# A change to a kernel

A Trainium2 kernel in raw Bass. Each change is traced through the code before it is run; then its result is given, and at the end why.

## The inputs

The reference program's inputs, by name, type and shape:

~~~text
L0_attn_x: float32 [4, 1024, 256]
L0_attn_W0: float32 [256, 256]
L0_attn_A_init: float32 [256, 8]
L0_attn_B_init: float32 [8, 256]
L0_attn_log_lr: float32 [256]
L0_attn_Wq: float32 [256, 256]
L0_attn_Wk: float32 [256, 256]
L0_attn_Wv: float32 [256, 256]
L0_attn_Wo: float32 [256, 256]
L0_attn_Wg: float32 [256, 256]
L0_attn_ln_g: float32 [256]
L0_attn_ln_b: float32 [256]
L0_attn_ls_g: float32 [256]
L0_ffn_gate_w: float32 [16, 256]
L0_ffn_Wg: float32 [16, 512, 256]
L0_ffn_Wu: float32 [16, 512, 256]
L0_ffn_Wd: float32 [16, 256, 512]
L0_ffn_Ws_g: float32 [512, 256]
L0_ffn_Ws_u: float32 [512, 256]
L0_ffn_Ws_d: float32 [256, 512]
L1_attn_gamma: float32 [256]
L1_attn_beta: float32 [256]
L1_attn_Wq: float32 [256, 1024]
L1_attn_Wkv: float32 [256, 2048]
L1_attn_Wo: float32 [1024, 256]
L1_ffn_Wr: float32 [8, 256]
L1_ffn_br: float32 [8]
L1_ffn_Wl1: float32 [8, 256, 1024]
L1_ffn_bl1: float32 [8, 1024]
L1_ffn_Wl2: float32 [8, 512, 256]
L1_ffn_bl2: float32 [8, 256]
L1_ffn_biases_N: float32 [8]
~~~

## The kernel

This version passes the check below. Parts that the changes do not touch are left out, as marked.

~~~python
from contextlib import ExitStack
import numpy as np
import concourse.bass as bass
from concourse import mybir
F32 = mybir.dt.float32
F32R = mybir.dt.float32r
I32 = mybir.dt.int32
U32 = mybir.dt.uint32
ALU = mybir.AluOpType
ACT = mybir.ActivationFunctionType
AX = mybir.AxisListType.X
ds = bass.ds
P = 128
B, T, C = 4, 1024, 256
N = B * T
NT = N // P
KC = C // P
CH = 512
NCH = N // CH
TC = CH // P
RANK = 8
EPS = 1e-5
ONE = 1
# ... lines 24 to 26 left out
HEADS, DH = 16, 64
INNER = HEADS * DH
PAIRS = HEADS // 2
TB = T // P
# ... lines 31 to 36 left out
class Steps:
    def __init__(self, eng, sem, per_turn=None):
        self.eng, self.sem, self.per_turn = eng, sem, per_turn
# ... lines 40 to 48 left out
    def wait(self):
        at = self.base + self.k
        self.eng.wait_ge(self.sem, (at if self.turn is None else self.turn * self.per_turn + at) + ONE)
class Scope:
# ... lines 53 to 55 left out
    def sb(self, name, cols, dt=F32, rows=P):
        return self.ctx.enter_context(self.nc.sbuf_tensor(f"{self.name}_{name}", [rows, cols], dt))
    def banks(self):
        ps = self.ctx.enter_context(self.nc.psum_tensor(f"{self.name}_ps", [P, 8 * CH], F32))
        self.all_banks = ps[:, :]
        return [ps[:, i * CH:(i + 1) * CH] for i in range(8)]
    def sem(self, name, software=False):
        assert not self.started
        self.from_one.append(not software)
        self.held.append(self.nc.alloc_semaphore(f"{self.name}_{name}"))
        return self.held[-1]
    def start(self):
        self.started = True
        engines = (self.nc.gpsimd, self.nc.vector, self.nc.scalar, self.nc.tensor, self.nc.sync)
        for i, sem in enumerate(x for x, one in zip(self.held, self.from_one) if one):
# ... lines 71 to 76 left out
    def sems(self, name, n=2, software=False):
        return [self.sem(f"{name}{i}", software) for i in range(n)]
# ... lines 79 to 82 left out
class Norm:
# ... lines 84 to 103 left out
    def invert(self, dve, st):
        dve.wait_ge(self.std_ready, 1 + ONE)
        st.done(dve.reciprocal(self.rstd[:, :], self.std[:, :]))
        st.wait()
        st.done(dve.tensor_tensor(out=self.t[:, :], in0=self.var[:, :], in1=self.rstd[:, :], op=ALU.mult))
        st.wait()
        st.done(dve.tensor_tensor(out=self.t[:, :], in0=self.t[:, :], in1=self.rstd[:, :], op=ALU.mult))
        st.wait()
        st.done(dve.tensor_scalar(self.t[:, :], self.t[:, :], -0.5, 1.5, ALU.mult, ALU.add))
        st.wait()
        st.done(dve.tensor_tensor(out=self.rstd[:, :], in0=self.rstd[:, :], in1=self.t[:, :], op=ALU.mult))
        st.wait()
def normalize(nc, name, d, first):
    with ExitStack() as ctx:
# ... lines 118 to 121 left out
        ident = s.sb("ident", P)
        gate_w = s.sb("gate_w", KC * n_exp)
        gain, off = s.sb("gain", KC), s.sb("off", KC)
        nx, nh = Norm(s, "nx"), Norm(s, "nh")
        logT = s.sb("logT", N, rows=n_exp)
        xT = d.xnT if first else None
        turned = [s.sb(f"turned{u}", KC * CH) for u in range(2)]
# ... lines 129 to 132 left out
        ps = s.banks()
        consts = s.sem("consts")
# ... lines 135 to 147 left out
        with nc.Block() as block:
            @block.sync
            def _(sp):
# ... lines 151 to 184 left out
            def _(dve):
# ... lines 186 to 213 left out
                with dve.Fori(0, H) as i:
                    st.loop(i, 2 * 2 * TC)
                    for u in range(2):
                        dve.wait_ge(turned_ps[u], KC * i + ONE)
                        dve.wait_ge(stored[u], 16 * i + ONE)
                        for t in range(TC):
                            at = i * (2 * TC) + (u * TC + t)
# ... lines 221 to 225 left out
                        for t in range(TC):
                            at = i * (2 * TC) + (u * TC + t)
# ... lines 228 to 238 left out
                with dve.Fori(0, H) as i:
                    st.loop(i, 2 * TC)
                    for u in range(2):
                        dve.wait_ge(turned_ps[u], KC * H + KC * i + ONE)
                        dve.wait_ge(stored[u], 16 * H + ONE)
                        for t in range(TC):
                            at = i * (2 * TC) + (u * TC + t)
# ... lines 246 to 251 left out
            def _(pe):
# ... lines 253 to 261 left out
                with pe.Fori(0, H) as i:
                    for u in range(2):
# ... lines 264 to 266 left out
                        for c in range(KC):
                            src = turned[u][:, c * CH:(c + 1) * CH]
# ... lines 269 to 275 left out
            def _(act):
# ... lines 277 to 295 left out
                with act.Fori(0, H) as i:
                    for u in range(2):
                        if not first:
                            act.wait_ge(stored[u], 16 * H + 16 * KC * i + ONE)
                        for c in range(KC):
                            act.wait_ge(turned_ps[u], KC * H + KC * i + c + 1 + ONE)
                            dst = d.hT[:, ds(i * (2 * CH) + c * N + u * CH, CH)] if first else turned[u][:, c * CH:(c + 1) * CH]
# ... lines 303 to 305 left out
def first_layer(nc, d):
    with ExitStack() as ctx:
        s = Scope(nc, "l0", ctx)
        wq, wk, wv, wg, w0 = (s.sb(x, KC * C) for x in ("wq", "wk", "wv", "wg", "w0"))
        wo = s.sb("wo", KC * C)
# ... lines 311 to 313 left out
        pos = s.sb("pos", T)
        ones = s.sb("ones", CH)
        sg, su, sd = s.sb("sg", KC * F0), s.sb("su", KC * F0), s.sb("sd", KF * C)
        ident = s.sb("ident", P)
        row0 = s.sb("row0", 1, rows=B * E0)
# ... lines 319 to 330 left out
        ps = s.banks()
        consts, router_in = s.sem("consts"), s.sem("router_in")
# ... lines 333 to 343 left out
        N_CONST = 15
        s.start()
        with nc.Block() as block:
            @block.sync
            def _(sp):
# ... lines 349 to 367 left out
            def _(pe):
                pe.wait_ge(router_in, 32 + ONE)
                for t in range(NT):
                    b, j = t // TB, t % TB
                    at = (j * B + b) * E0
# ... lines 373 to 445 left out
            def _(act):
# ... lines 447 to 479 left out
            def _(dve):
# ... lines 481 to 505 left out
                with dve.Fori(0, HB) as i:
                    st.loop(i, 2 * (2 * 3 + 4 * KC) + KC)
                    for u in range(2):
# ... lines 509 to 512 left out
                        def pick(r):
                            st.done(dve.max(best[:, :], work[:, :]))
                            st.wait()
                            at = i * 32 + (u * 2 + r) * 8
# ... lines 517 to 560 left out
                        for j in range(2):
                            dve.wait_ge(o_ps, 2 * g + j + 1 + ONE)
                            half = xr[u][:, j * 2 * C:(j + 1) * 2 * C]
# ... lines 564 to 574 left out
def experts(nc, d):
    with ExitStack() as ctx:
        s = Scope(nc, "ex", ctx)
        wg, wu, wd = ([s.sb(f"{n}{u}", w) for u in range(2)] for n, w in (("wg", KC * F0), ("wu", KC * F0), ("wd", KF * C)))
        ident = s.sb("ident", P)
# ... lines 580 to 585 left out
        ps = s.banks()
        consts, picked, go, added = s.sem("consts"), s.sem("picked"), s.sem("go"), s.sem("added")
        w_in, gathered, scattered = s.sems("w_in"), s.sems("gathered", software=True), s.sems("scattered", software=True)
        t_ps, xt_done, ffn_ps, gel_done, hid_done, dn_ps, eo_done = (s.sem(x) for x in ("t_ps", "xt_done", "ffn_ps", "gel_done", "hid_done", "dn_ps", "eo_done"))
        HE = E0 // 2
        s.start()
        with nc.Block() as block:
            @block.sync
            def _(sp):
                sp.dma_start(ident[:, :], d.ident).then_inc(consts, 16)
                def load(e, u):
                    sp.dma_start(wg[u][:, :], d.w["eg"][ds(e * P, P), :]).then_inc(w_in[u], 16)
                    sp.dma_start(wu[u][:, :], d.w["eu"][ds(e * P, P), :]).then_inc(w_in[u], 16)
                    sp.dma_start(wd[u][:, :], d.w["ed"][ds(e * P, P), :]).then_inc(w_in[u], 16)
# ... lines 600 to 607 left out
            def _(pool):
                by_expert = d.slot_row[:, :].rearrange("p (b e) -> p b e", b=B)
                def gather(i, u):
                    if not isinstance(i, int):
                        pool.wait_ge(scattered[u], 16 * B * i)
                    pool.tensor_copy(rows[u][:, :].unsqueeze(2), by_expert[:, :, ds(i * 2 + u, 1)]).then_inc(picked, 1)
                    pool.wait_ge(picked, i * 2 + u + 1 + ONE)
                    pool.wait_ge(t_ps, KC * 2 * i + ONE)
                    pool.sem_inc(go, 1)
                    for b in range(B):
                        pool.indirect_dma_start(out=xg[u][:, b * C:(b + 1) * C], out_offset=None, in_=d.xn["n0"],
                                                in_offset=bass.IndirectOffsetOnAxis(ap=rows[u][:, b:b + 1], axis=0)).then_inc(gathered[u], 16)
                def scatter(i, u):
# ... lines 621 to 623 left out
                    pool.sem_inc(added, 1)
# ... lines 625 to 640 left out
            def _(pe):
# ... lines 642 to 649 left out
                def expert(i, u, follow):
                    e = i * 2 + u
                    pe.wait_ge(xt_done, KC * (e + 1) + ONE)
                    pe.wait_ge(w_in[u], 48 * (i + 1) + ONE)
# ... lines 654 to 668 left out
                pe.wait_ge(consts, 16 + ONE)
# ... lines 670 to 676 left out
            def _(act):
                def turned(e, u):
                    for c in range(KC):
                        act.wait_ge(t_ps, KC * e + c + 1 + ONE)
                        act.activation(xT[u][c][:, :], ps[c], ACT.Copy).then_inc(xt_done, 1)
# ... lines 682 to 694 left out
            def _(dve):
                with dve.Fori(0, HE) as i:
                    for u in range(2):
                        e = i * 2 + u
                        for f in range(KF):
                            dve.wait_ge(gel_done, KF * e + f + 1 + ONE)
                            dve.tensor_tensor(out=hid[f][:, :], in0=gel[f % 2][:, :], in1=ps[3 + 2 * (f % 2)], op=ALU.mult).then_inc(hid_done, 1)
                        dve.wait_ge(added, e + ONE)
                        for b in range(B):
                            if b % 2 == 0:
                                dve.wait_ge(dn_ps, 2 * e + b // 2 + 1 + ONE)
                            dve.tensor_scalar(eo[u][:, b * C:(b + 1) * C], ps[6 + b // 2][:, (b % 2) * C:(b % 2 + 1) * C],
                                              d.slot_w[:, ds(b * E0 + e, 1)], None, ALU.mult).then_inc(eo_done, 1)
RING = 3
UNITS = 2 * TB
LAG = 4
# ... lines 711 to 759 stand in the diff
        s = Scope(nc, "at", ctx)
        h = s.sb("h", KC * T)
        w = [s.sb(f"w{u}", KC * QKV) for u in range(2)]
# ... lines 763 to 795 stand in the diff
        def run(eng, act_on, end=lambda b: None):
            act_on(FIRST_PLAN[0], -1, -1, 1)
            with eng.Fori(0, B - 1) as b:
                with eng.Fori(0, PAIRS // 2) as i:
                    for u in range(2):
                        act_on(BOTH[0], b * PAIRS + (i * 2 + u), i * 2 + u, u)
                end(b)
            it = (B - 1) * PAIRS
            with eng.Fori(0, PAIRS // 2 - 1) as i:
                for u in range(2):
                    act_on(BOTH[0], i * 2 + (it + u), i * 2 + u, u)
            act_on(BOTH[0], it + PAIRS - 2, PAIRS - 2, 0)
            act_on(LAST[0], it + PAIRS - 1, PAIRS - 1, 1)
            end(B - 1)
        def ring_uses(plan, it):
# ... lines 811 to 832 stand in the diff
                            sp.wait_ge(qkv_read, (b * PAIRS + (i * 2 + u + 1)) * TB + ONE)
                            sp.dma_start(w[u][:, :], d.w["qkv"][ds(i * (2 * P) + (2 + u) * P, P), :]).then_inc(w_in[u], 16)
# ... lines 835 to 848 stand in the diff
                sp.wait_ge(slots_zeroed, 16 * ZERO_PARTS + ONE)
# ... lines 850 to 919 stand in the diff
                                last = pe.matmul(ring[bank][:, t * C:(t + 1) * C], oT[:, (2 * n + t) * P:(2 * n + t + 1) * P],
                                                 wo[:, ds(pr * C, C)] if not isinstance(pr, int) else wo[:, pr * C:(pr + 1) * C],
                                                 start=True, stop=True)
                            last.then_inc(full[bank], 1)
# ... lines 924 to 969 stand in the diff
                            act.activation(oT[:, n * QW:(n + 1) * QW], ps[6][:, 0:QW], ACT.Copy).then_inc(o_done, 1)
                run(act, act_on)
            @block.gpsimd
# ... lines 973 to 997 stand in the diff
                    for x in range(RING):
                        if isinstance(b, int):
                            dve.wait_ge(read[x], (B * PAIRS - 1) * R_PAIR + R_FIRST + used(LAST[1], x) + ONE)
                        else:
                            dve.wait_ge(read[x], (b + 1) * (PAIRS * R_PAIR) + R_FIRST + ONE)
                    dve.wait_ge(slots_zeroed, 16 * ZERO_PARTS + ONE)
                    dve.wait_ge(y_out, b * 16 + ONE)
                    dve.tensor_copy(y_stage[:, :], y[:, :]).then_inc(y_staged, 1)
                    dve.wait_ge(y_staged, b + 1 + ONE)
                    dve.memset(y[:, :], 0.0).then_inc(y_zero, 1)
                    dve.wait_ge(y_zero, b + 2 + ONE)
# ... lines 1009 to 1036 stand in the diff
                                              in0=ring[bank][:, 0:4 * DH].rearrange("p (m e c) -> p m e c", m=2, e=2),
                                              in1=cos[:, n * 2 * DH:(n + 1) * 2 * DH].rearrange("p (m c) -> p m c", m=2).unsqueeze(2).to_broadcast([P, 2, 2, DH]),
                                              op=ALU.mult)
                            dve.tensor_tensor(out=t2[n % 2][:, :].rearrange("p (m h c) -> p m h c", m=4, h=2),
                                              in0=ring[bank][:, 0:4 * DH].rearrange("p (m h c) -> p m h c", m=4, h=2)[:, :, ::-1, :],
                                              in1=sin[:, n * 4 * DH:(n + 1) * 4 * DH].rearrange("p (m h c) -> p m h c", m=4, h=2),
                                              op=ALU.mult).then_inc(qkv_read, 1)
# ... lines 1044 to 1050 stand in the diff
                            dve.wait_ge(full[bank], r + use // RING + 1 + ONE)
                            part_y = y[:, n * 2 * C:(n + 1) * 2 * C]
                            dve.tensor_tensor(out=part_y, in0=part_y, in1=ring[bank], op=ALU.add).then_inc(read[bank], 1)
                dve.wait_ge(y_zero, 1 + ONE)
                run(dve, act_on, end)
def route(nc, d):
    with ExitStack() as ctx:
        s = Scope(nc, "rt", ctx)
        W = NT * E1
        ident, before, ones = s.sb("ident", P), s.sb("before", P), s.sb("ones", P)
        logT = s.sb("logT", N, rows=E1)
        br, bias, rank = s.sb("br", E1), s.sb("bias", E1), s.sb("rank", E1)
# ... lines 1063 to 1073 left out
        ps = s.banks()
        consts, log_in, xn_in = s.sem("consts"), s.sem("log_in"), s.sem("xn_in")
        tok_ps, less_max, expd, masks, counted, steps, slots_done = (s.sem(x) for x in (
            "tok_ps", "less_max", "expd", "masks", "counted", "steps", "slots_done"))
        sent = s.sem("sent", software=True)
# ... lines 1079 to 1085 left out
        with nc.Block() as block:
            @block.sync
            def _(sp):
                sp.dma_start(logT[:, :], d.logT["n1"]).then_inc(log_in, 16)
                for dst, src in ((ident, d.ident), (before, d.before), (br, d.w["br"]), (bias, d.w["bias"]), (rank, d.rank), (tile_no, d.tile_no)):
                    sp.dma_start(dst[:, :], src).then_inc(consts, 16)
                sp.dma_start(tiles(xn[:, :], NT), d.xn["n1"].rearrange("(t p) c -> p t c", p=P)).then_inc(xn_in, 16)
                for dst, src in ((d.moe_ident, d.ident), (d.moe_w1, d.w["w1"]), (d.moe_w2, d.w["w2"]), (d.moe_b1, d.w["bl1"]), (d.moe_b2, d.w["bl2"])):
                    sp.dma_start(dst[:, :], src).then_inc(d.moe_in, 16)
            @block.gpsimd
            def _(pool):
# ... lines 1097 to 1104 left out
            def _(pe):
                pe.wait_ge(log_in, 16 + ONE)
                pe.wait_ge(consts, 16 * 6 + ONE)
# ... lines 1108 to 1112 left out
                pe.matmul(ps[2][:, 0:W], ones[:, :], both[:, :], start=True, stop=True).then_inc(counted, 1)
            @block.scalar
            def _(act):
                act.wait_ge(less_max, 1 + ONE)
                act.activation(w[:, :], w[:, :], ACT.Exp).then_inc(expd, 1)
            @block.vector
            def _(dve):
# ... lines 1120 to 1124 left out
                dve.wait_ge(consts, 16 * 6 + ONE)
# ... lines 1126 to 1129 left out
                dve.tensor_tensor(out=te(w), in0=te(sc), in1=bcast(top[:, :], E1), op=ALU.subtract).then_inc(less_max, 1)
# ... lines 1131 to 1178 left out
def moe(nc, d):
    with ExitStack() as ctx:
        s = Scope(nc, "moe", ctx)
        w1, w2, b1, b2, ident, consts = d.moe_w1, d.moe_w2, d.moe_b1, d.moe_b2, d.moe_ident, d.moe_in
# ... lines 1183 to 1187 left out
        ps = s.banks()
        x_in, y_out = s.sems("x_in"), s.sems("y_out")
        xt_ps, xt_done, a_ps, b_ps, a_read, silu_done, b_read, hid_done, ht_ps, ht_done, y_ps, y_done = (s.sem(x) for x in (
# ... lines 1191 to 1203 left out
        with nc.Block() as block:
            @block.sync
            def _(sp):
# ... lines 1207 to 1223 left out
            def _(pe):
# ... lines 1225 to 1231 left out
                def step(j, u, first, last_one):
                    e = expert_of(pe, j)
                    e_before = None if first else expert_of(pe, j - 1)
                    def half(o, bank, signal):
# ... lines 1236 to 1269 left out
            def _(act):
# ... lines 1271 to 1288 left out
            def _(dve):
# ... lines 1290 to 1295 left out
                def step(j, u, first, last):
                    e = expert_of(dve, j)
                    dve.wait_ge(a_ps, j + 1 + ONE)
                    dve.tensor_tensor(out=gate[u][:, :], in0=ps[2 * u], in1=b1[:, ds(e * (2 * H1), H1)], op=ALU.add).then_inc(a_read, 1)
                    dve.wait_ge(b_ps, j + 1 + ONE)
                    dve.tensor_tensor(out=up[u][:, :], in0=ps[2 * u + 1], in1=b1[:, ds(e * (2 * H1) + H1, H1)], op=ALU.add).then_inc(b_read, 1)
# ... lines 1302 to 1309 left out
def combine(nc, d):
    with ExitStack() as ctx:
# ... lines 1312 to 1314 left out
        loaded, z_done, th_done, out_done, stored = (s.sems(x) for x in ("loaded", "z_done", "th_done", "out_done", "stored"))
        gathered = s.sems("gathered", software=True)
        steps = s.sem("steps")
        s.start()
        with nc.Block() as block:
            @block.gpsimd
            def _(pool):
                for g in range(NCH):
# ... lines 1323 to 1325 left out
                    for t in range(TC):
                        for k in range(TOP):
                            at = k * NT + g * TC + t
                            pool.indirect_dma_start(out=y[u][k][:, t * C:(t + 1) * C], out_offset=None, in_=d.yd,
                                                    in_offset=bass.IndirectOffsetOnAxis(ap=d.tok_slot[:, at:at + 1], axis=0)).then_inc(gathered[u], 16)
            @block.sync
            def _(sp):
# ... lines 1333 to 1343 left out
            def _(act):
# ... lines 1345 to 1349 left out
            def _(dve):
# ... lines 1351 to 1376 left out
def build(nc, d):
    def scratch(name, shape):
        return nc.dram_tensor(name, shape, F32, kind="Internal").ap()
# ... lines 1380 to 1382 left out
    d.hT1 = scratch("hT1_cols", [C, N])
# ... lines 1384 to 1395 left out
    with ExitStack() as kept:
# ... lines 1397 to 1399 left out
        with ExitStack() as weights:
# ... lines 1401 to 1403 left out
            d.moe_in = k.sem("loaded")
# ... lines 1405 to 1408 left out
def kernel(**inputs):
# ... lines 1410 to 1415 left out
        return np.concatenate([cols(m) for m in a], 1)
# ... lines 1417 to 1428 left out
        "br": every(f1["br"]), "bias": every(f1["biases_N"]),
    }
    three = (a1["Wq"], a1["Wkv"][:, :INNER], a1["Wkv"][:, INNER:])
    w["qkv"] = np.concatenate([cols(np.concatenate([m[:, p * 2 * DH:(p + 1) * 2 * DH] for m in three], 1)) for p in range(PAIRS)])
    freq = (1.0 / 10000.0 ** (np.arange(0, DH, 2, dtype=np.float32) / DH)).astype(np.float32)
    angle = (np.arange(T, dtype=np.float32)[:, None] * freq[None]).astype(np.float64)
    def rotary(lo, hi, heads):
        head = np.concatenate([lo, hi], 1)
        return each([np.concatenate([head * SCALE] * heads + [head] * heads, 1)[t * P:(t + 1) * P] for t in range(TB)]).astype(np.float32)
    tables = {
        "ident": np.eye(P, dtype=np.float32),
# ... lines 1440 to 1446 stand in the diff
    }
    nc = bacc.Bacc("TRN2", target_bir_lowering=False, num_devices=1)
    arrays = {}
    def given(name, a):
        arrays["in_" + name] = a = np.ascontiguousarray(a)
        return nc.dram_tensor("in_" + name, list(a.shape), mybir.dt.from_np(a.dtype), kind="ExternalInput").ap()
    d = Arrays()
    d.x = given("x", a0["x"].reshape(N, C))
    d.w = {n: given("w_" + n, a) for n, a in w.items()}
    d.gate_w = {"n0": given("gate_w", cols(f0["gate_w"].T)), "n1": given("Wr", cols(f1["Wr"].T))}
# ... lines 1457 to 1463 stand in the diff
    r = run_bass_kernel_spmd(nc, [arrays], core_ids=[0])
    return r.results[0]["out"].reshape(B, T, C)
~~~

## The check

Each version is built for the chip and then run in the instruction-level simulator with its race detector on. The run must end, and the outputs must be finite and agree with the reference within bounds. A version can fail by a data race, a semaphore race, a deadlock, NaN or inf, wrong values, a read of memory that it has not written, or a refusal by the build. The simulator fills memory that was never written with NaN and refuses most reads of bytes that still belong to an earlier tile.

## Change 1, to the kernel above

~~~diff
--- before.py
+++ after.py
@@ -711,49 +711,50 @@
 QW = 2 * P
 BF16 = mybir.dt.bfloat16
 def pair_plan(now, follow):
-    plan, x = [], 0
+    plan = []
     def add(*event):
         plan.append(event)
-    def turned_operands(count):
-        nonlocal x
-        for _ in range(count if follow else 0):
-            add("X", x)
-            x += 1
     if now:
-        for n in range(LAG, UNITS + LAG):
-            if follow and n - LAG < TB:
-                add("A", n - LAG)
-            add("T", n - LAG)
-            if n < UNITS:
-                add("S", n)
-            elif follow and n < UNITS + 2:
-                add("N", n - UNITS)
-            if (n - LAG) // 2 >= 4:
-                add("U", n - LAG)
-            more = 2 if 10 <= n < 16 else 0
-            turned_operands(more // 2)
-            if n % 4 == 0 and n > 4:
-                add("V", n // 4 - 2)
-            if n % 4 == 3 and n > 7:
-                add("W", n // 4 - 2)
-            turned_operands(more // 2)
-        if follow:
-            add("N", 2)
-        add("V", 3)
-        if follow:
-            add("N", 3)
-        add("W", 3)
+        for t in range(TB):
+            if t + 1 < TB:
+                add("R", t + 1)
+            elif follow:
+                add("Q", 0)
+            if follow:
+                add("A", t)
+            for j in range((t + 2) // 2):
+                add("T", (t, j))
+            if t + 2 < TB:
+                add("S", t + 2)
+            elif follow:
+                add("N", t + 2 - TB)
+            if t < 2:
+                add("Y", t)
+            if t in (4, 5) and follow:
+                add("X", t - 4)
+            if t + 2 < TB:
+                add("E", t + 2)
+            elif follow:
+                add("F", t + 2 - TB)
+            if t % 2 == 0 and t >= 2:
+                add("W", t // 2 - 1)
+            if t % 2 == 1:
+                add("V", t // 2)
+        add("W", TB // 2 - 1)
     else:
         for n in range(TB):
             add("A", n)
-        turned_operands(12)
-        for n in range(LAG):
-            add("N", n)
-    assert x == (12 if follow else 0)
-    out, ring = [], 0 if now else 1
+            if n in (4, 5):
+                add("X", n - 4)
+        add("N", 0)
+        add("F", 0)
+        add("N", 1)
+        add("F", 1)
+        add("Q", 0)
+    out, ring = [], 0 if now else 2
     for kind, n in plan:
         out.append((kind, n, ring))
-        ring += kind in "TUXWA"
+        ring += kind in "TXYWA"
     return out, ring
 def attention(nc, d):
     with ExitStack() as ctx:
@@ -763,33 +764,33 @@
         wo = s.sb("wo", PAIRS * C)
         cos, sin = s.sb("cos", TB * 2 * DH), s.sb("sin", TB * 4 * DH)
         ident = s.sb("ident", P)
-        ident_b, mask_b = s.sb("ident_b", P, BF16), s.sb("mask_b", P, BF16)
-        mask = s.sb("mask", P)
-        t1, t2, rot = ([s.sb(f"{n}{j}", 4 * DH) for j in range(2)] for n in ("t1", "t2", "rot"))
-        parts = s.sb("parts", TB * 12 * DH)
-        qT = [[s.sb(f"qT{u}{e}", T, F32R) for e in range(2)] for u in range(2)]
-        kT = [[[s.sb(f"kT{u}{e}{o}", T, F32R) for o in range(2)] for e in range(2)] for u in range(2)]
+        ident2, mask2 = s.sb("ident2", 2 * P), s.sb("mask2", 2 * P)
+        ident_b, mask_b = s.sb("ident_b", 2 * P, BF16), s.sb("mask_b", 2 * P, BF16)
+        t1, t2 = ([s.sb(f"{n}{j}", 4 * DH) for j in range(2)] for n in ("t1", "t2"))
+        rot = s.sb("rot", TB * 4 * DH)
+        qT, kT = ([s.sb(f"{n}{u}", T) for u in range(2)] for n in ("qT", "kT"))
         v = [s.sb(f"v{u}", TB * 2 * DH) for u in range(2)]
         p = [s.sb(f"p{j}", T) for j in range(LAG)]
-        pT = [[s.sb(f"pT{j}{e}", (j + 1) * 2 * QW) for e in range(2)] for j in range(4)]
+        pT = [s.sb(f"pT{j}", (j + 1) * 4 * QW) for j in range(4)]
         nmax, rsum = s.sb("nmax", UNITS), s.sb("rsum", UNITS)
         oT = s.sb("oT", T)
         y, y_stage = s.sb("y", TB * C), s.sb("y_stage", TB * C)
         ps = s.banks()
         ring = [ps[4], ps[5], ps[7]]
-        def scores(n):
-            at = n % 2 * 2 * CH
-            return s.all_banks[:, at:at + (n // 2 + 1) * P]
+        def scores(t, e):
+            return s.all_banks[:, e * 2 * CH:e * 2 * CH + (t + 1) * P]
         consts, bf_done = s.sem("consts"), s.sem("bf_done")
-        h_in, y_out = s.sem("h_in"), s.sem("y_out")
+        h_in, h_ready = s.sems("h_in"), s.sems("h_ready")
+        y_out = s.sem("y_out")
         w_in = s.sems("w_in")
-        qkv_read, rot_done, hi_done, lo_done = (s.sem(x) for x in ("qkv_read", "rot_done", "hi_done", "lo_done"))
+        qkv_read, rot_done = s.sem("qkv_read"), s.sem("rot_done")
         s_ps, max_done, exp_done, inv_done, norm_done = (s.sem(x) for x in ("s_ps", "max_done", "exp_done", "inv_done", "norm_done"))
         full, read = s.sems("full", RING), s.sems("read", RING)
         o_ps, o_done = s.sem("o_ps"), s.sem("o_done")
         y_staged, y_zero = s.sem("y_staged"), s.sem("y_zero")
         zeros_made, slots_zeroed = s.sem("zeros_made"), s.sem("slots_zeroed")
         ZERO_PARTS = SLOTS * C // (P * TB * C)
+        N_CONST = 7
         FIRST_PLAN, BOTH, LAST = pair_plan(False, True), pair_plan(True, True), pair_plan(True, False)
         R_FIRST, R_PAIR = FIRST_PLAN[1] // RING, BOTH[1] // RING
         assert BOTH[1] % RING == 0 and FIRST_PLAN[1] % RING == 0
@@ -811,22 +812,24 @@
             return 0 if plan is FIRST_PLAN[0] else it * R_PAIR + R_FIRST
         def used(turns, bank):
             return (turns + RING - 1 - bank) // RING
-        def part(t, m, o):
-            return parts[:, ((t * 4 + m) * 3 + o) * DH:((t * 4 + m) * 3 + o + 2) * DH]
-        def tile_parts(t):
-            return parts[:, t * 12 * DH:(t + 1) * 12 * DH].rearrange("p (m o c) -> p m o c", m=4, o=3)
+        def uses_to(plan, wanted):
+            return max(at for what, of, at in plan if wanted(what, of)) + 1
         s.start()
         with nc.Block() as block:
             @block.sync
             def _(sp):
-                for dst, src in ((ident, d.ident), (mask, d.mask), (wo, d.w["wo1"]), (cos, d.cos), (sin, d.sin)):
+                for dst, src in ((ident, d.ident), (ident2, d.ident2), (mask2, d.mask2), (wo, d.w["wo1"]), (cos, d.cos), (sin, d.sin)):
                     sp.dma_start(dst[:, :], src).then_inc(consts, 16)
-                def open_sequence(b):
+                sp.dma_start(w[0][:, :], d.w["qkv"][0:P, :]).then_inc(w_in[0], 16)
+                def load_h(b, half):
                     for c in range(KC):
-                        sp.dma_start(h[:, c * T:(c + 1) * T], d.hT1[c * P:(c + 1) * P, ds(b * T, T)]).then_inc(h_in, 16)
-                    sp.wait_ge(h_in, (b + 1) * (16 * KC) + ONE)
-                    for u in range(2):
-                        sp.dma_start(w[u][:, :], d.w["qkv"][u * P:(u + 1) * P, :]).then_inc(w_in[u], 16)
+                        sp.dma_start(h[:, c * T + half * CH:c * T + (half + 1) * CH],
+                                     d.hT1[c * P:(c + 1) * P, ds(b * T + half * CH, CH)]).then_inc(h_in[half], 16)
+                def h_loaded(b, half):
+                    sp.wait_ge(h_in[half], (b + 1) * (16 * KC) + ONE)
+                    sp.sem_inc(h_ready[half], PAIRS)
+                def first_weights(u):
+                    sp.dma_start(w[u][:, :], d.w["qkv"][u * P:(u + 1) * P, :]).then_inc(w_in[u], 16)
                 def other_weights(b):
                     with sp.Fori(0, PAIRS // 2 - 1) as i:
                         for u in range(2):
@@ -835,14 +838,26 @@
                 def store(b):
                     sp.wait_ge(y_staged, b + 1 + ONE)
                     sp.dma_start(d.y[ds(b * T, T), :].rearrange("(t p) c -> p t c", p=P), tiles(y_stage[:, :], TB)).then_inc(y_out, 16)
-                open_sequence(0)
+                load_h(0, 0)
+                load_h(0, 1)
+                sp.dma_start(ident[:, :], d.ident).then_inc(consts, 16)
+                first_weights(1)
+                h_loaded(0, 0)
+                h_loaded(0, 1)
                 sp.wait_ge(zeros_made, 1 + ONE)
                 for j in range(ZERO_PARTS):
                     sp.dma_start(d.xd[j * TB * P:(j + 1) * TB * P, :].rearrange("(p r) c -> p (r c)", p=P), y_stage[:, :]).then_inc(slots_zeroed, 16)
                 with sp.Fori(0, B - 1) as b:
                     other_weights(b)
+                    sp.wait_ge(qkv_read, (b + 1) * (PAIRS * TB) - TB + ONE)
+                    first_weights(0)
+                    sp.wait_ge(qkv_read, (b + 1) * (PAIRS * TB) - TB // 2 + ONE)
+                    load_h(b + 1, 0)
+                    h_loaded(b + 1, 0)
                     sp.wait_ge(qkv_read, (b + 1) * (PAIRS * TB) + ONE)
-                    open_sequence(b + 1)
+                    load_h(b + 1, 1)
+                    first_weights(1)
+                    h_loaded(b + 1, 1)
                     store(b)
                 other_weights(B - 1)
                 store(B - 1)
@@ -850,70 +865,79 @@
                 sp.wait_ge(y_out, 16 * B + ONE)
             @block.tensor
             def _(pe):
-                pe.wait_ge(consts, 16 * 5 + ONE)
+                pe.wait_ge(consts, 16 * N_CONST + ONE)
                 pe.wait_ge(bf_done, 2 + ONE)
-                pe.sem_inc(full[0], 1)
-                pe.sem_inc(read[0], 1)
+                for bank in range(2):
+                    pe.sem_inc(full[bank], 1)
+                    pe.sem_inc(read[bank], 1)
                 def act_on(plan, it, pr, u):
                     r, nx = ring_uses(plan, it), it + 1
-                    last_x = max([at for what, _, at in plan if what == "X"], default=0) + 1
                     for kind, n, use in plan:
+                        bank = use % RING
                         if kind == "A":
                             if n == 0:
                                 pe.wait_ge(w_in[1 - u], (it + u) * 8 + 16 + ONE)
-                            bank = use % RING
+                            if n % 4 == 0:
+                                pe.wait_ge(h_ready[n // 4], nx + 1 + ONE)
                             pe.wait_ge(read[bank], r + use // RING + ONE)
                             for k in range(KC):
                                 last = pe.matmul(ring[bank][:, 0:QKV], h[:, k * T + n * P:k * T + (n + 1) * P],
                                                  w[1 - u][:, k * QKV:(k + 1) * QKV], start=k == 0, stop=k == KC - 1)
                             last.then_inc(full[bank], 1)
-                        elif kind == "X":
-                            m, half = n % 6, n // 6
-                            pe.wait_ge(lo_done, nx * TB + 4 * (half + 1) + ONE)
-                            bank = use % RING
+                        elif kind in "XY":
+                            half = int(kind == "Y")
+                            of = nx if kind == "X" else it
+                            pe.wait_ge(rot_done, of * TB + 4 * (half + 1) + ONE)
                             pe.wait_ge(read[bank], r + use // RING + ONE)
                             for t in range(4):
-                                src = part(4 * half + t, m if m < 2 else 2 + (m - 2) // 2, int(m in (3, 5)))
-                                last = pe.transpose(ring[bank][:, t * P:(t + 1) * P], src, ident[:, :])
+                                at = (4 * half + t) * 4 * DH + n * P
+                                last = pe.transpose(ring[bank][:, t * P:(t + 1) * P], rot[:, at:at + P], ident[:, :])
                             last.then_inc(full[bank], 1)
                         elif kind in "SN":
-                            e, t = n % 2, n // 2
                             of, x = (it, u) if kind == "S" else (nx, 1 - u)
-                            if kind == "N" and n == 0:
-                                for bank in range(RING):
-                                    pe.wait_ge(read[bank], r + used(last_x, bank) + ONE)
-                            if plan is not FIRST_PLAN[0] or n >= 2:
-                                pe.wait_ge(exp_done, of * UNITS + (n - 1) + ONE)
-                            width = (t + 1) * P
+                            if (kind, n) in (("N", 0), ("S", 4)):
+                                operands = uses_to(plan, lambda what, m: what == ("X" if kind == "N" else "Y"))
+                                for b in range(RING):
+                                    pe.wait_ge(read[b], r + used(operands, b) + ONE)
+                            width = (n + 1) * P
                             for at in range(0, width, CH):
                                 to = min(at + CH, width)
-                                bank = ps[2 * e + at // CH]
-                                pe.matmul(bank[:, 0:to - at], qT[x][e][:, t * P:(t + 1) * P], kT[x][e][0][:, at:to], start=True, stop=False)
-                                if to == width:
-                                    pe.matmul(bank[:, to - at - P:to - at], ident_b[:, :], mask_b[:, :], start=False, stop=False,
-                                              skip_group_check=True)
-                                last = pe.matmul(bank[:, 0:to - at], qT[x][e][:, t * P:(t + 1) * P], kT[x][e][1][:, at:to], start=False, stop=True)
-                            last.then_inc(s_ps, 1)
-                        elif kind in "TU":
-                            pe.wait_ge(norm_done, it * UNITS + n + 1 + ONE)
-                            bank, k0 = use % RING, 4 * (kind == "U")
+                                for e in range(2):
+                                    if at == 0 and (plan is not FIRST_PLAN[0] or n >= 1):
+                                        pe.wait_ge(exp_done, of * UNITS + (2 * n - 1 + e) + ONE)
+                                    pe.matmul(ps[2 * e + at // CH][:, 0:to - at], qT[x][e * DH:(e + 1) * DH, n * P:(n + 1) * P],
+                                              kT[x][e * DH:(e + 1) * DH, at:to], start=True, stop=to < width)
+                            lo = n * P % CH
+                            for j in range(2):
+                                for e in range(2):
+                                    last = pe.matmul(ps[2 * e + n * P // CH][:, lo:lo + P], ident_b[e * DH:(e + 1) * DH, j * P:(j + 1) * P],
+                                                     mask_b[e * DH:(e + 1) * DH, j * P:(j + 1) * P], start=False, stop=j == 1,
+                                                     skip_group_check=True)
+                                    if j == 1:
+                                        last.then_inc(s_ps, 1)
+                        elif kind == "T":
+                            t, j = n
+                            if j == 0:
+                                pe.wait_ge(norm_done, it * UNITS + 2 * t + 2 + ONE)
                             pe.wait_ge(read[bank], r + use // RING + ONE)
-                            for k in range(k0, min(k0 + 4, n // 2 + 1)):
-                                last = pe.transpose(ring[bank][:, (k - k0) * P:(k - k0 + 1) * P], p[n % LAG][:, k * P:(k + 1) * P], ident[:, :])
+                            for i in range(4 * j, min(4 * j + 4, 2 * (t + 1))):
+                                k, e = i // 2, i % 2
+                                last = pe.transpose(ring[bank][:, (i - 4 * j) * P:(i - 4 * j + 1) * P],
+                                                    p[(2 * t + e) % LAG][:, k * P:(k + 1) * P], ident[:, :])
                             last.then_inc(full[bank], 1)
                         elif kind == "V":
-                            before = max(at for what, of, at in plan if what in "TU" and of <= 4 * n + 3) + 1
-                            for bank in range(RING):
-                                pe.wait_ge(read[bank], r + used(before, bank) + ONE)
+                            turned = uses_to(plan, lambda what, m: what == "T" and m[0] <= 2 * n + 1)
+                            for b in range(RING):
+                                pe.wait_ge(read[b], r + used(turned, b) + ONE)
                             pe.wait_ge(o_done, 4 * it + n + ONE)
                             for k in range(2 * (n + 1)):
                                 skip = max(0, k * P - n * QW)
                                 for e in range(2):
+                                    at = (k * 2 + e) * QW
                                     last = pe.matmul(ps[6][e * DH:(e + 1) * DH, skip:QW], v[u][:, (k * 2 + e) * DH:(k * 2 + e + 1) * DH],
-                                                     pT[n][e][:, k * QW + skip:(k + 1) * QW], start=k == 0, stop=k == 2 * (n + 1) - 1)
+                                                     pT[n][:, at + skip:at + QW], start=k == 0, stop=k == 2 * (n + 1) - 1)
                             last.then_inc(o_ps, 1)
                         elif kind == "W":
-                            bank = use % RING
                             pe.wait_ge(o_done, 4 * it + n + 1 + ONE)
                             pe.wait_ge(read[bank], r + use // RING + ONE)
                             for t in range(2):
@@ -924,46 +948,31 @@
                 run(pe, act_on)
             @block.scalar
             def _(act):
-                act.wait_ge(consts, 16 * 5 + ONE)
-                act.activation(ident_b[:, :], ident[:, :], ACT.Copy).then_inc(bf_done, 1)
-                act.activation(mask_b[:, :], mask[:, :], ACT.Copy).then_inc(bf_done, 1)
+                act.wait_ge(consts, 16 * N_CONST + ONE)
+                act.activation(ident_b[:, :], ident2[:, :], ACT.Copy).then_inc(bf_done, 1)
+                act.activation(mask_b[:, :], mask2[:, :], ACT.Copy).then_inc(bf_done, 1)
                 def act_on(plan, it, pr, u):
                     r = ring_uses(plan, it)
-                    def high(n):
-                        act.wait_ge(rot_done, (it + 1) * TB + n + 1 + ONE)
-                        x4 = rot[n % 2][:, :].rearrange("p (m c) -> p m c", m=4).unsqueeze(2).to_broadcast([P, 4, 2, DH])
-                        act.activation(tile_parts(n)[:, :, 0:3:2, :].bitcast(F32R), x4, ACT.Copy).then_inc(hi_done, 1)
-                    def exp(of, n):
-                        act.wait_ge(max_done, of * UNITS + n + 1 + ONE)
-                        act.activation(p[n % LAG][:, 0:(n // 2 + 1) * P], scores(n), ACT.Exp, bias=nmax[:, n:n + 1],
-                                       accum_out=rsum[:, n:n + 1]).then_inc(exp_done, 1)
                     for kind, n, use in plan:
-                        if kind in "SN":
-                            if n >= 1:
-                                exp(it if kind == "S" else it + 1, n - 1)
-                            elif plan is not FIRST_PLAN[0]:
-                                exp(it, UNITS - 1)
-                            if n == TB + LAG and plan is not LAST[0]:
-                                high(TB - 1)
-                        elif kind in "TU":
-                            if plan is LAST[0] and kind == "T" and n == UNITS - LAG:
-                                exp(it, UNITS - 1)
-                            quarter, q = n // 4, n // 2 % 2
-                            bank, k0 = use % RING, 4 * (kind == "U")
-                            k1 = min(k0 + 4, n // 2 + 1)
+                        bank = use % RING
+                        if kind in "EF":
+                            of = it if kind == "E" else it + 1
+                            for e in range(2):
+                                unit = 2 * n + e
+                                act.wait_ge(max_done, of * UNITS + unit + 1 + ONE)
+                                act.activation(p[unit % LAG][:, 0:(n + 1) * P], scores(n, e), ACT.Exp, bias=nmax[:, unit:unit + 1],
+                                               accum_out=rsum[:, unit:unit + 1]).then_inc(exp_done, 1)
+                        elif kind == "T":
+                            t, j = n
+                            i0, i1 = 4 * j, min(4 * j + 4, 2 * (t + 1))
                             act.wait_ge(full[bank], r + use // RING + 1 + ONE)
-                            dst = pT[quarter][n % 2][:, k0 * QW:k1 * QW].rearrange("p (k c) -> p k c", c=QW)[:, :, q * P:(q + 1) * P]
-                            act.activation(dst, ring[bank][:, 0:(k1 - k0) * P].rearrange("p (k c) -> p k c", c=P), ACT.Copy).then_inc(read[bank], 1)
-                        elif kind == "A":
-                            if n >= 1:
-                                high(n - 1)
-                            if n == TB - 1 and plan is FIRST_PLAN[0]:
-                                high(n)
-                        elif kind == "X":
-                            m, half = n % 6, n // 6
-                            bank = use % RING
+                            dst = pT[t // 2][:, i0 * QW:i1 * QW].rearrange("p (k c) -> p k c", c=QW)[:, :, t % 2 * P:(t % 2 + 1) * P]
+                            act.activation(dst, ring[bank][:, 0:(i1 - i0) * P].rearrange("p (k c) -> p k c", c=P), ACT.Copy).then_inc(read[bank], 1)
+                        elif kind in "XY":
+                            half = int(kind == "Y")
+                            x = u if kind == "Y" else 1 - u
                             act.wait_ge(full[bank], r + use // RING + 1 + ONE)
-                            dst = qT[1 - u][m] if m < 2 else kT[1 - u][(m - 2) // 2][m % 2]
+                            dst = (qT, kT)[n][x]
                             act.activation(dst[:, half * CH:(half + 1) * CH], ring[bank], ACT.Copy).then_inc(read[bank], 1)
                         elif kind == "V":
                             act.wait_ge(o_ps, 4 * it + n + 1 + ONE)
@@ -973,25 +982,14 @@
             def _(pool):
                 def act_on(plan, it, pr, u):
                     nx = it + 1
-                    def rotate(n):
-                        pool.wait_ge(lo_done, nx * TB + max(n - 1, 0) + ONE)
-                        pool.wait_ge(qkv_read, nx * TB + n + 1 + ONE)
-                        pool.tensor_tensor(out=rot[n % 2][:, :], in0=t1[n % 2][:, :], in1=t2[n % 2][:, :], op=ALU.add).then_inc(rot_done, 1)
-                    def low(n):
-                        pool.wait_ge(hi_done, nx * TB + n + 1 + ONE)
-                        x4 = rot[n % 2][:, :].rearrange("p (m c) -> p m c", m=4)
-                        p4 = tile_parts(n)
-                        pool.tensor_tensor(out=p4[:, :, 1, :], in0=x4, in1=p4[:, :, 0, :], op=ALU.subtract).then_inc(lo_done, 1)
-                    if plan is not LAST[0]:
-                        for n in range(TB + 1):
-                            if n < TB:
-                                rotate(n)
-                            if n >= 1:
-                                low(n - 1)
+                    for kind, n, use in plan:
+                        if kind == "A":
+                            pool.wait_ge(qkv_read, nx * TB + n + 1 + ONE)
+                            pool.tensor_tensor(out=rot[:, n * 4 * DH:(n + 1) * 4 * DH], in0=t1[n % 2][:, :], in1=t2[n % 2][:, :], op=ALU.add).then_inc(rot_done, 1)
                 run(pool, act_on)
             @block.vector
             def _(dve):
-                dve.wait_ge(consts, 16 * 5 + ONE)
+                dve.wait_ge(consts, 16 * N_CONST + ONE)
                 dve.memset(y_stage[:, :], 0.0).then_inc(zeros_made, 1)
                 dve.memset(y[:, :], 0.0).then_inc(y_zero, 1)
                 def end(b):
@@ -1009,28 +1007,26 @@
                 def act_on(plan, it, pr, u):
                     r, nx = ring_uses(plan, it), it + 1
                     alone = plan is FIRST_PLAN[0]
-                    def invert(of, n):
-                        dve.wait_ge(exp_done, of * UNITS + n + 1 + ONE)
-                        dve.reciprocal(rsum[:, n:n + 1], rsum[:, n:n + 1]).then_inc(inv_done, 1)
-                        dve.wait_ge(inv_done, of * UNITS + n + 1 + ONE)
-                        buf = p[n % LAG][:, 0:(n // 2 + 1) * P]
-                        dve.tensor_scalar(buf, buf, rsum[:, n:n + 1], None, ALU.mult).then_inc(norm_done, 1)
                     for kind, n, use in plan:
+                        bank = use % RING
                         if kind in "SN":
                             of = it if kind == "S" else nx
-                            dve.wait_ge(s_ps, of * UNITS + n + 1 + ONE)
-                            dve.tensor_reduce(out=nmax[:, n:n + 1], in_=scores(n), axis=AX, op=ALU.max, negate=True).then_inc(max_done, 1)
-                            if n >= 2:
-                                invert(of, n - 2)
-                            elif not alone:
-                                invert(it, UNITS - 2 + n)
-                            if n == UNITS - 1 and plan is LAST[0]:
-                                invert(of, n - 1)
-                                invert(of, n)
+                            for e in range(2):
+                                unit = 2 * n + e
+                                dve.wait_ge(s_ps, of * UNITS + unit + 1 + ONE)
+                                dve.tensor_reduce(out=nmax[:, unit:unit + 1], in_=scores(n, e), axis=AX, op=ALU.max, negate=True).then_inc(max_done, 1)
+                        elif kind in "RQ":
+                            of = it if kind == "R" else nx
+                            dve.wait_ge(exp_done, of * UNITS + 2 * n + 2 + ONE)
+                            dve.reciprocal(rsum[:, 2 * n:2 * n + 2], rsum[:, 2 * n:2 * n + 2]).then_inc(inv_done, 1)
+                            dve.wait_ge(inv_done, of * TB + n + 1 + ONE)
+                            for e in range(2):
+                                unit = 2 * n + e
+                                buf = p[unit % LAG][:, 0:(n + 1) * P]
+                                dve.tensor_scalar(buf, buf, rsum[:, unit:unit + 1], None, ALU.mult).then_inc(norm_done, 1)
                         elif kind == "A":
                             if not alone or n >= 2:
                                 dve.wait_ge(rot_done, nx * TB + (n - 1) + ONE)
-                            bank = use % RING
                             dve.wait_ge(full[bank], r + use // RING + 1 + ONE)
                             dve.tensor_copy(v[1 - u][:, n * 2 * DH:(n + 1) * 2 * DH], ring[bank][:, 4 * DH:6 * DH])
                             dve.tensor_tensor(out=t1[n % 2][:, :].rearrange("p (m e c) -> p m e c", m=2, e=2),
@@ -1044,7 +1040,6 @@
                             dve.wait_ge(qkv_read, nx * TB + n + 1 + ONE)
                             dve.nop().then_inc(read[bank], 1)
                         elif kind == "W":
-                            bank = use % RING
                             if n == 0:
                                 for x in range(RING):
                                     dve.wait_ge(read[x], r + ONE)
@@ -1440,7 +1435,8 @@
         "pos": every((1.0 / (1.0 + 0.1 * np.log(np.arange(1, T + 1, dtype=np.float64)))).astype(np.float32)),
         "row0": (np.arange(B * E0) // E0 * T).astype(np.float32)[:, None],
         "cos": rotary(np.cos(angle), np.cos(angle), 1), "sin": rotary(-np.sin(angle), np.sin(angle), 2),
-        "mask": np.triu(np.full((P, P), -3e38, np.float32), 1),
+        "ident2": np.tile(np.eye(P, dtype=np.float32).reshape(2, DH, P).transpose(1, 0, 2).reshape(DH, 2 * P), (2, 1)),
+        "mask2": np.tile(np.triu(np.full((P, P), -3e38, np.float32), 1).reshape(2, DH, P).transpose(1, 0, 2).reshape(DH, 2 * P), (2, 1)),
         "before": np.triu(np.ones((P, P), np.float32), 1),
         "rank": every(np.arange(E1, 0, -1, dtype=np.float32)),
         "tile_no": every(np.arange(SLOT_TILES, dtype=np.float32)),
@@ -1457,7 +1453,8 @@
     d.gain = {"n0": given("ln_g", cols(a0["ln_g"][:, None])), "n1": given("gamma", cols(a1["gamma"][:, None]))}
     d.off = {"n0": given("ln_b", cols(a0["ln_b"][:, None])), "n1": given("beta", cols(a1["beta"][:, None]))}
     t = {n: given(n, a) for n, a in tables.items()}
-    d.ident, d.pos, d.row0, d.cos, d.sin, d.mask = t["ident"], t["pos"], t["row0"], t["cos"], t["sin"], t["mask"]
+    d.ident, d.pos, d.row0, d.cos, d.sin = t["ident"], t["pos"], t["row0"], t["cos"], t["sin"]
+    d.ident2, d.mask2 = t["ident2"], t["mask2"]
     d.before, d.rank, d.tile_no = t["before"], t["rank"], t["tile_no"]
     d.out = nc.dram_tensor("out", [N, C], F32, kind="ExternalOutput").ap()
     build(nc, d)
~~~

### Trace

1. The diff, hunk by hunk.
- `pair_plan`: new events R, Q, E, F, Y; T indexed by (t, j); the ring starts at 2 in the first plan; T, X, Y, W and A each take a ring turn.
- Buffers: `mask`, `parts` and F32R `qT`/`kT` go; `ident2`, `mask2`, one `rot` of 8 tiles, plain `qT`/`kT` and merged `pT` come. `h_in` is split in two; `h_ready` and `N_CONST = 7` are new.
- `uses_to` replaces `part`/`tile_parts`.
- sync: a new const list, `load_h` by halves, `first_weights`, a later `ident` load, a new sequence turnover.
- tensor, scalar, gpsimd, vector: bodies follow the new plan.
- host tables: `ident2`, `mask2`.

2. Ring counts. BOTH has T 1+1+2+2+3+3+4+4 = 20, X 2, Y 2, W 4, A 8, so 36, and 36 % 3 = 0. FIRST runs from 2 through 8 A and 2 X to 12, so `R_FIRST` = 4. Banks 0 and 1 get one `full` and one `read` from `for bank in range(2)`, which stands for turns 0 and 1. The first A has use 2, bank 2, and waits `read[2]` ≥ 0 + ONE; the next has use 3, bank 0, and waits 1 + ONE. The counts close. LAST has 26 turns, which `used(LAST[1], x)` covers.

3. Space. `parts` (24576 bytes) goes; q/k fall from 12 tensors of 4096 to 4; `pT` stays at 40960; `rot` grows from 2048 to 8192. The total falls.

4. Score matmuls. Operands `qT[x][e * DH:(e + 1) * DH, ...]` start at partition 0 or 64 with K = 64, so they are two row tiles. The Trainium skill's PSUM page says different row tiles may not write one bank at once. The outputs are `ps[2 * e + at // CH]`: banks 0/1 for e=0 and 2/3 for e=1. The mask matmuls keep that split. Flags: n=5 opens chunk 0 with start and stop, opens chunk 1 with start and no stop, then adds the mask at lo = 128 with `stop=j == 1` and `skip_group_check=True`. Host `ident2[p, j*128+c]` is eye row j*64+p, and `mask2` matches, so the two j sum to the full mask. The bank split and the mask sum close.

5. Is a score bank rewritten while being read? S(n) waits `exp_done` ≥ 16·of + 2n−1+e. For n=2, e=0 that is 3: units 0..2, and unit 2 is the last reader of e=0's banks. For e=1 it is 4. For N(0) it is 16·nx − 1 and 16·nx: units 14 and 15 of the current pair. exp waits `max_done`, so the reduction is finished too. Closed.

6. `p` and `pT`. E(2) overwrites p[0], p[1], which T(0) transposes. PE issues T(0) before S(2), matmuls complete in program order by the TensorE page, and exp follows `s_ps` through `max_done`. At t=6, T(6) precedes N(0), which overwrites units 12 and 13. `pT[n]` has columns (k·2+e)·QW; T writes i = 2k+e with half t % 2. The half never written, k = 2n+1 with q=0, is skipped by `skip` = 128. V waits `uses_to` over T with m[0] ≤ 2n+1, so all ACT copies are finished.

7. `rot`, X and Y. X reads tiles 0–3 of the next pair after `rot_done` ≥ 8·nx + 4; Y reads tiles 4–7 of the current pair after 8·it + 8. Pool's write of tile 4 follows `qkv_read` for A(4), which follows PE's A(4), and PE issued Y(0), Y(1) at t=0,1. So the old tile is read before it is overwritten. N(0) at t=6 waits for X's copies and needs columns below 512; S(4) at t=2 waits for Y's copies. S(2) and S(3) use half 0 only. Closed.

8. Could the queues form a cycle? DVE's R(t+1) waits E(t+1), which ACT issued at slot t−1, or F(1) of the earlier plan for t=0. T(t) waits `norm_done` 16·it + 2t + 2, and R(t) stands at slot t−1. Q(0) at t=7 waits F(0) at t=6, which waits N(0) at t=6. Y at t=0 waits A(7) of the preceding plan. In FIRST, N0, F0, N1, F1, Q0 are in dependency order. Every wait points backward or to a peer already free to run. `inv_done` ≥ 8·of + n + 1 matches one reciprocal per R or Q.

9. Sequence turnover. At `qkv_read` ≥ 64(b+1) − 8, pair 6 has finished with w[0], so `first_weights(0)` is safe. At − 4, tiles 0–3 of pair 7 are read, so half 0 of `h` may be replaced; at 64(b+1), half 1 and w[1]. Each half gets KC = 2 DMAs of 16, and `h_loaded` waits the full 32(b+1) before `sp.sem_inc(h_ready[half], PAIRS)`. A waits nx + 1, at most 8(b+1) within sequence b. Sound.

10. Constants. The first list is `ident, ident2, mask2, wo, cos, sin`: six DMAs. After `load_h(0, 0)` and `load_h(0, 1)` comes another:
`sp.dma_start(ident[:, :], d.ident).then_inc(consts, 16)`.
Six plus one is seven, and waits of `16 * N_CONST + ONE` ask for 112, so the count agrees and no reader of `ident` runs before both loads land. Is the second write ordered after the first? Both destinations are `ident[:, :]`, 128 × 512 bytes. Between them sync issues `ident2`, `mask2`, `wo`, `cos`, `sin`, `w[0]` and four `h` loads. There is no `sp.wait_ge` among them; the first wait on sync is `h_loaded(0, 0)`, after the second `ident` load.

11. Does one queue supply that order? The Trainium skill's DMA page says that two DMAs through the same engine or queue are not ordered in completion: an earlier one is not guaranteed to have finished writing, and only its completion semaphore orders it. The two writes of `ident` are therefore an unordered write-write pair. Both carry the same bytes, so values cannot show it, but a race detector looks at accesses. The pair occurs once, unconditionally, at the start of this block, on every schedule.

12. Remaining places. `t1`/`t2` reuse waits `rot_done` 8·nx + n − 1, which is tile n−2. `v[1 - u]` is overwritten only after PE's new A, which follows the old V(3). `oT` columns are rewritten after an `o_ps` that follows the old W on PE. No fault there.

13. Weighing. Plan, ring, PSUM banks and turnover hold by steps 2 to 9. The one fault found is the double load of `ident` in steps 10 and 11, with nothing waiting between the two DMAs. It is met early, before any attention compute. The forecast is a data race; the remaining doubt is whether two same-queue writes of the same bytes are reported.

Verdict before the run: it fails with a data race (chance of passing: 22 in 100).

### Result

The version failed with a data race.

~~~text
RaceCondition: Single-core race (core 0)
WRITE(at_ident) without proper synchronization with prior op WRITE(at_ident) that updates at_consts to 17, but this WRITE only waited on at_consts >= 0 since its last clear or decrement (262 increments before that are not counted). Both are SDMA packets (numbered per (queue, engine) ring, over the whole run, in the order their producers registered them): prior is packets on HWDGE queue of SP (qSPDynamicHW) engines 0,1,2,3,4,5,6,7,8,9,10,11,12,13,14,15 (#165 on engine 0); current is packets on HWDGE queue of SP (qSPDynamicHW) engines 0,1,2,3,4,5,6,7,8,9,10,11,12,13,14,15 (#176 on engine 0): sam [cut]
Prior Instruction I-3342 :  SP DMACopy out=[dt.float32@at_ident_set:[[128, 128], [1, 128]]] in=[dt.float32@in_ident_set:[[128, 128], [1, 128]]] queue=qSPDynamicHW mode=Copy oob_is_err=True cce_op=AluOpType.bypass single_packet=False ant_dge_precooked=True  update:S[at_consts]+=16
Current Instruction I-3353 :  SP DMACopy out=[dt.float32@at_ident_set:[[128, 128], [1, 128]]] in=[dt.float32@in_ident_set:[[128, 128], [1, 128]]] queue=qSPDynamicHW mode=Copy oob_is_err=True cce_op=AluOpType.bypass single_packet=False ant_dge_precooked=True  update:S[at_consts]+=16
~~~

## Why change 1 failed

Another version passed the same check. Against the failing version:

~~~diff
--- before.py
+++ after.py
@@ -790,7 +790,7 @@
         y_staged, y_zero = s.sem("y_staged"), s.sem("y_zero")
         zeros_made, slots_zeroed = s.sem("zeros_made"), s.sem("slots_zeroed")
         ZERO_PARTS = SLOTS * C // (P * TB * C)
-        N_CONST = 7
+        N_CONST = 6
         FIRST_PLAN, BOTH, LAST = pair_plan(False, True), pair_plan(True, True), pair_plan(True, False)
         R_FIRST, R_PAIR = FIRST_PLAN[1] // RING, BOTH[1] // RING
         assert BOTH[1] % RING == 0 and FIRST_PLAN[1] % RING == 0
@@ -840,7 +840,6 @@
                     sp.dma_start(d.y[ds(b * T, T), :].rearrange("(t p) c -> p t c", p=P), tiles(y_stage[:, :], TB)).then_inc(y_out, 16)
                 load_h(0, 0)
                 load_h(0, 1)
-                sp.dma_start(ident[:, :], d.ident).then_inc(consts, 16)
                 first_weights(1)
                 h_loaded(0, 0)
                 h_loaded(0, 1)
@@ -900,14 +899,14 @@
                                 for b in range(RING):
                                     pe.wait_ge(read[b], r + used(operands, b) + ONE)
                             width = (n + 1) * P
+                            lo = n * P % CH
+                            if plan is not FIRST_PLAN[0] or n >= 1:
+                                pe.wait_ge(exp_done, of * UNITS + 2 * n + ONE)
                             for at in range(0, width, CH):
                                 to = min(at + CH, width)
                                 for e in range(2):
-                                    if at == 0 and (plan is not FIRST_PLAN[0] or n >= 1):
-                                        pe.wait_ge(exp_done, of * UNITS + (2 * n - 1 + e) + ONE)
                                     pe.matmul(ps[2 * e + at // CH][:, 0:to - at], qT[x][e * DH:(e + 1) * DH, n * P:(n + 1) * P],
-                                              kT[x][e * DH:(e + 1) * DH, at:to], start=True, stop=to < width)
-                            lo = n * P % CH
+                                              kT[x][e * DH:(e + 1) * DH, at:to], start=True, stop=True)
                             for j in range(2):
                                 for e in range(2):
                                     last = pe.matmul(ps[2 * e + n * P // CH][:, lo:lo + P], ident_b[e * DH:(e + 1) * DH, j * P:(j + 1) * P],
~~~

The sync block starts six loads on `consts`, the first being `sp.dma_start(dst[:, :], src)` with `(ident, d.ident)`. After `w[0]` and both `load_h` calls it issues `sp.dma_start(ident[:, :], d.ident).then_inc(consts, 16)` again. No `sp.wait_ge` stands between the two, so the second write of `ident` is not ordered after the first. The message names exactly this pair, I-3342 and I-3353, both writing `at_ident`: the prior brings `at_consts` to 17 (16 + ONE), and the current one had waited only for `at_consts >= 0`.

The deciding rule is on the Trainium skill's DMA page: two DMAs through the same engine or queue are not ordered in the completion of their writes; a wait on the first one's completion semaphore orders them. The message enforces it.

The repair deletes the second load and sets `N_CONST = 6`, so the waits ask for 6 · 16 = 96 increments plus ONE. One write is left: a cure.

On a chip the values would survive: both DMAs copy the same bytes from `d.ident`, and every engine that uses the constants waits for 16 · 7 = 112 increments, all of both loads, before reading. Only the checker objects.

The trace in hindsight. The forecast was right, and by the real cause: steps 10 and 11 found the two unordered writes of `ident` and named the rule. The result settles the doubt left in step 13: two same-queue writes of the same bytes are reported.

Steps 4 and 5 are untested on one point rather than refuted: step 4's "Flags" sentence accepts `stop=to < width` from the code alone, and the passing version has `stop=True` and one `exp_done` wait of 2 · n for both heads. No run shows whether the old form alone would pass: not run.

Step 8's ordering argument and the closures of steps 5 to 7 and 9 were not tested by this run, which stopped on the constants.

One sentence of step 6 is wrong in its wording: N(0) writes score banks in PSUM, and it is F(0), the exp after it, that overwrites `p[0]` and `p[1]`, which held units 12 and 13. Its conclusion stands, because T(6) precedes N(0) on PE and F(0) follows N(0).

To carry over. When a change adds a DMA to a list of constant loads, look for a destination that an earlier DMA already writes with no wait between the two; a semaphore total that agrees at the readers does not order the writes.
